# A change to a kernel

A Trainium2 kernel in raw Bass. Each change is traced through the code before it is run; then its result is given, and at the end why.

## The inputs

The reference program's inputs, by name, type and shape:

~~~text
x: float32 [8, 128, 512]
ctx_4096: float32 [8, 128, 512]
g_xattn: float32 [1]
g_ffn: float32 [1]
L0_xattn_Wq: float32 [1536, 512]
L0_xattn_Wk: float32 [384, 512]
L0_xattn_Wv: float32 [384, 512]
L0_xattn_Wo: float32 [512, 1536]
L0_ffn_gate_qweight: int32 [64, 1376]
L0_ffn_gate_scales: float32 [4, 1376]
L0_ffn_gate_qzeros: int32 [4, 172]
L0_ffn_gate_g_idx: int32 [512]
L0_ffn_up_qweight: int32 [64, 1376]
L0_ffn_up_scales: float32 [4, 1376]
L0_ffn_up_qzeros: int32 [4, 172]
L0_ffn_up_g_idx: int32 [512]
L0_ffn_down_qweight: int32 [172, 512]
L0_ffn_down_scales: float32 [10, 512]
L0_ffn_down_qzeros: int32 [10, 64]
L0_ffn_down_g_idx: int32 [1376]
~~~

## The kernel

This version passes the check below. Parts that the changes do not touch are left out, as marked.

~~~python
from contextlib import ExitStack
import concourse.bass as bass
from concourse import mybir
F32 = mybir.dt.float32
F32R = mybir.dt.float32r
I32 = mybir.dt.int32
ALU = mybir.AluOpType
ACT = mybir.ActivationFunctionType
AX = mybir.AxisListType
P = 128
BATCH, TOK, D = 8, 128, 512
HEADS, KV, HD = 16, 4, 96
GROUP = HEADS // KV
DC = D // P
PAIRS = BATCH // 2
QT = 3
TAIL = 32
INTER = 1376
NT = (INTER + P - 1) // P
LAST_N = INTER - (NT - 1) * P
SCALE = float(HD) ** -0.5
EPS = 1e-5
HIGH, LOW = 0, 1
PASSES = ((HIGH, HIGH), (HIGH, LOW), (LOW, HIGH))
PACK = 8
ZB = 2
NB = INTER // ZB
GATE_GROUPS, DOWN_GROUPS = D // P, INTER // P
UNITS = 2 * KV
PRO_STEPS = """
    k0 k1 k2 H2 H3 H0 H1 K0 q0 K1 q1 K2 q2 Q0.0 v0 Q0.1 v1 Q0.2 v2 q3 q4 q5 Z
    Q1.0 q6 q7 q8 q9 q10 q11 o6 o7 o8 o9 o10 o11 Q1.1 Q1.2 o0 o1 o2 o3 o4 o5 S8 E8 S9 R8 E9""".split()
PAIR_STEPS = """
    V0 V1 R1 V2 V3
    P0 Q2.0 S2 D0 O0 E2 R2 Q2.1
    P1 Q2.2 S3 D1 O1 E3 Y0 R3 L
    P2 Q3.0 Q3.1 S4 D2 O2 E4 Y1 R4 A
    P3 Q3.2 H0 S5 D3 O3 E5 Y2 R5
    P4 H1 H2 S6 H3 D4 O4 E6 Y3 R6
    P5 Q0.0 Q0.1 S7 D5 O5 E7 Y4 R7 Q0.2
    P6 K0 K1 D6 K2 O6 P7 Y5 O7 S8 E8 Y6 Q1.0 Q1.1 R8 Y7 Q1.2 S9 E9""".split()
LAST_STEPS = """
    V0 V1 R1 N0 V2 N1 V3
    P0 Q2.0 S2 D0 O0 E2 R2 Q2.1
    P1 Q2.2 S3 D1 O1 E3 Y0 R3 T0
    P2 Q3.0 Q3.1 S4 D2 O2 E4 Y1 R4 T1
    P3 Q3.2 S5 D3 O3 E5 Y2 R5 N2
    P4 S6 D4 O4 E6 Y3 R6 T2
    P5 S7 D5 O5 E7 Y4 R7
    P6 X0 X1 W0 Y5 X2 O6 X3 P7 G O7 Y6 W1 X4 X5 U Y7""".split()
EARLY = 6
W_EARLY = 2
def pair_steps(last):
    return LAST_STEPS if last else PAIR_STEPS
def ring_jobs(steps):
    return [s for s in steps if s[0] in "VQHKOYXkvqo"]
PRO_JOBS = len(ring_jobs(PRO_STEPS))
PRO_SPLIT = PRO_JOBS
PAIR_JOBS = len(ring_jobs(pair_steps(False)))
PAIR_SPLIT = PAIR_JOBS - UNITS
ATT_BANK = len(ring_jobs(LAST_STEPS)) % 2
ATT_SPLIT = PRO_SPLIT + (PAIRS - 1) * PAIR_SPLIT + len(ring_jobs(LAST_STEPS)) - UNITS
ATT_JOBS = PRO_JOBS + (PAIRS - 1) * PAIR_JOBS + len(ring_jobs(pair_steps(True)))
class Ring:
    def __init__(self, i, steps):
        self.jobs = ring_jobs(steps)
        self.split = [j for j in self.jobs if j[0] != "Y"]
        self.steps = steps
        if isinstance(i, int) and i < 0:
            self.first, self.first_split, self.depth = 0, 0, 4
            self.before = 0
        else:
            self.first, self.first_split = i * PAIR_JOBS + PRO_JOBS, i * PAIR_SPLIT + PRO_SPLIT
            self.depth = 2
            self.before = self.first
    def bank(self, job):
        return self.jobs.index(job) % self.depth
    def done(self, job):
        return self.first + (self.jobs.index(job) + 1)
    def slot(self, job):
        n = self.jobs.index(job)
        if isinstance(self.first, int) and self.depth == 4:
            return max(n - 3, 0)
        return self.first + (n - 1) if n else self.before
    def high(self, job):
        return self.first_split + (self.split.index(job) + 1)
def dequant_blocks(i, last):
    out = [("gate", 0, i, P), ("gate", 1, i, P), ("up", 0, i, P), ("up", 1, i, P)]
    for k in range(3):
        if last and 3 * i + k >= NT:
            continue
        rows = LAST_N if last and 3 * i + k == NT - 1 else P
        out.append(("down", 0, i * 3 + k, rows))
    return out
BLOCKS_PER_PAIR = 7
ZROWS = GATE_GROUPS * ZB
ZTAB = 2 * ZROWS + DOWN_GROUPS
def build(nc, x, ctx, g_xattn, g_ffn, Wq, Wk, Wv, Wo, gate, up, down, out):
    quant = {"gate": gate, "up": up, "down": down}
    with ExitStack() as top:
        def sem(name):
            return top.enter_context(nc.semaphore(name))
        def sbuf(stack, name, shape, dt=F32):
            return stack.enter_context(nc.sbuf_tensor(name, shape, dt))
        x1_scratch = nc.dram_tensor("x1_scratch", (BATCH, TOK, D), F32, kind="Internal").ap()
        wgu_scratch = nc.dram_tensor("wgu_scratch", (2, DC, P, INTER), F32, kind="Internal").ap()
        wo_scratch = nc.dram_tensor("wo_scratch", (KV, P, 2, QT, D), F32, kind="Internal").ap()
        wd_scratch = nc.dram_tensor("wd_scratch", (NT * P, D), F32, kind="Internal").ap()
        table_gu = nc.dram_tensor("table_gu", (2, GATE_GROUPS * ZB, 2, NB), F32, kind="Internal").ap()
        table_d = nc.dram_tensor("table_d", (DOWN_GROUPS, 2, D), F32, kind="Internal").ap()
        ps_scores = top.enter_context(nc.psum_tensor("ps_scores", [P, 2, GROUP * 256], F32))
        ps_pt = top.enter_context(nc.psum_tensor("ps_pt", [P, 2, 512], F32))
        ps_ring = top.enter_context(nc.psum_tensor("ps_ring", [P, 2, 512], F32))
        ident = sbuf(top, "ident", [P, P])
# ... lines 115 to 163 left out
        x2T = sbuf(ffn, "x2T", [P, 2, DC, BATCH * TOK], F32R)
# ... lines 165 to 183 left out
        ring_full, ring_high, ring_free = sem("ring_full"), sem("ring_high"), sem("ring_free")
        s_full, maxed, expd, recip, normed = (sem(n) for n in ("s_full", "maxed", "expd", "recip", "normed"))
        pt_full, pt_high, pt_low = sem("pt_full"), sem("pt_high"), sem("pt_low")
        xres_in, x1_out = sem("xres_in"), sem("x1_out")
        gi_chain = sem("gi_chain")
        zraw_clear, zraw_in, table_out, z_chain = (sem(n) for n in ("zraw_clear", "zraw_in", "table_out", "z_chain"))
        gathered, q_in = [sem("gathered0"), sem("gathered1")], [sem("q_in0"), sem("q_in1")]
        idx_ready, unpacked, w_ready, w_out, dq_chain = (
            sem(n) for n in ("idx_ready", "unpacked", "w_ready", "w_out", "dq_chain"))
        stage_in = [sem("stage_in0"), sem("stage_in1")]
        stage_d_in = [sem("stage_d_in0"), sem("stage_d_in1")]
        gu_high, gu_low, d_high, d_low = (sem(n) for n in ("gu_high", "gu_low", "d_high", "d_low"))
        passed_v, passed_p = sem("passed_v"), sem("passed_p")
        x1_in = [sem(f"x1_in{k}") for k in range(EARLY // 2)]
        f_stat, f_mv, f_var, f_rstd, f_ln = (sem(n) for n in ("f_stat", "f_mv", "f_var", "f_rstd", "f_ln"))
        g_full, u_full, silu_done, h_done, h_high, h_low, down_done = (
            sem(n) for n in ("g_full", "u_full", "silu_done", "h_done", "h_high", "h_low", "down_done"))
        f_y_full, f_y_free = sem("f_y_full"), sem("f_y_free")
        res_in, o_out = sem("res_in"), sem("o_out")
        block = top.enter_context(nc.Block())
        def ring_bank(n):
            return ps_ring[:, n] if n < 2 else ps_pt[:, n - 2]
        def in_rows(src, i):
            return src[bass.ds(i * 2, 2)].rearrange("b p d -> p b d")
        @block.sync
        def _(sp):
            sp.dma_start(wk_raw[0:HD], Wk[0:QT * HD].rearrange("(j p) d -> p j d", p=HD)).then_inc(wk_in, 16)
            sp.dma_start(wk_raw[HD:P], Wk[QT * HD:].rearrange("(j p) d -> p j d", p=TAIL)).then_inc(wk_in, 16)
            sp.dma_start(xin[:, 0:2, :], in_rows(x, 0)).then_inc(x_in, 16)
            sp.dma_start(xin[:, 2:4, :], in_rows(ctx, 0)).then_inc(ctx_in, 16)
# ... lines 214 to 222 left out
            def store_wo(kv, done):
                sp.wait_ge(ring_free, pro.done(f"o{kv * QT + QT - 1}"))
                sp.dma_start(wo_scratch[kv], woT[kv % 2][:].bitcast(F32)).then_inc(done, 16)
            sp.wait_ge(zraw_clear, 1)
# ... lines 227 to 241 left out
            def raw_block(i, last, k):
                name, cb, t, rows = dequant_blocks(i, last)[k]
                qw = quant[name][0]
                width, cols = (NB, INTER) if name != "down" else (D, D)
                if k >= 2:
                    sp.wait_ge(w_out, i * (BLOCKS_PER_PAIR * 16) + (k - 1) * 16)
                src = bass.AP(qw.tensor, t * (P // PACK * cols) + cb * NB, [[cols, rows // PACK], [0, PACK], [1, width]])
                sp.dma_start(dq_q[0:rows, k % 2, 0:width], src).then_inc(q_in[k % 2], 16)
            def store_block(i, last, k):
                name, cb, t, rows = dequant_blocks(i, last)[k]
                sp.wait_ge(w_ready, i * BLOCKS_PER_PAIR + (k + 1))
                if name == "down":
                    dst = wd_scratch[bass.ds(t * P, rows)]
                    sp.dma_start(dst, dq_q[0:rows, k % 2, 0:D].bitcast(F32)).then_inc(w_out, 16)
                else:
                    dst = wgu_scratch[("gate", "up").index(name)].rearrange("c p n -> (c p) n")
                    sp.dma_start(dst[bass.ds(t * P, P), cb * NB:(cb + 1) * NB], dq_q[:, k % 2].bitcast(F32)).then_inc(w_out, 16)
            def load_gu(n):
                w = P if n < NT - 1 else LAST_N
                if n >= 2:
                    sp.wait_ge(gu_low, n - 1)
                for m in range(2):
                    src = wgu_scratch[m, :, :, n * P:n * P + w].rearrange("c p n -> p c n")
                    sp.dma_start(st_gu[:, n % 2, m, :, 0:w], src).then_inc(stage_in[n % 2], 16)
            def load_d(n):
                w = P if n < NT - 1 else LAST_N
                if n >= 2:
                    sp.wait_ge(d_low, n - 1)
                sp.dma_start(st_d[0:w, n % 2], wd_scratch[n * P:n * P + w]).then_inc(stage_d_in[n % 2], 16)
            def body(i, last):
                ring = Ring(i, pair_steps(last))
                blocks = len(dequant_blocks(i, last))
                if last:
                    sp.wait_ge(ring_full, ring.first)
                    for k in range(EARLY // 2):
                        sp.dma_start(x1n[:, 2 * k:2 * k + 2], x1_scratch[2 * k:2 * k + 2].rearrange("m p d -> p m d")).then_inc(x1_in[k], 16)
                if not last:
                    sp.wait_ge(ring_full, ring.first)
                    sp.dma_start(xin[:, 0:2, :], in_rows(x, i + 1)).then_inc(x_in, 16)
                    sp.dma_start(xin[:, 2:4, :], in_rows(ctx, i + 1)).then_inc(ctx_in, 16)
                raw_block(i, last, 0)
                raw_block(i, last, 1)
                for k in range(blocks):
                    store_block(i, last, k)
                    if k + 2 < blocks:
                        raw_block(i, last, k + 2)
                    if last and k == 3:
                        load_gu(0)
                        load_gu(1)
                if last:
                    load_gu(2)
                for b in range(2):
                    sp.wait_ge(ring_free, ring.done(f"Y{UNITS - 2 + b}"))
                    sp.dma_start(x1_scratch[bass.ds(i * 2 + b, 1)].rearrange("b p d -> (b p) d"), xres[:, b]).then_inc(x1_out, 16)
                if not last:
                    sp.wait_ge(w_out, i * (BLOCKS_PER_PAIR * 16) + BLOCKS_PER_PAIR * 16)
                    sp.wait_ge(x1_out, i * 32 + 32)
                    sp.dma_start(xres[:], in_rows(x, i + 1)).then_inc(xres_in, 16)
# ... lines 300 to 307 left out
            def load_res(hf):
                sp.dma_start(res[:], x1_scratch[hf * 4:hf * 4 + 4].rearrange("m p d -> p m d")).then_inc(res_in, 16)
# ... lines 310 to 323 left out
        def _(pool):
# ... lines 325 to 331 left out
            def ln_power(n):
                pool.wait_ge(ln_var, n)
                nc.gpsimd.tensor_tensor(out=rstd[:, 0:2], in0=veps[:, 0:2], in1=neg_half[:, 0:2], op=ALU.pow).then_inc(ln_rstd, 1)
            def ffn_power(k):
                pool.wait_ge(f_var, k + 1)
                cols = slice(2 * k, 2 * k + 2)
                nc.gpsimd.tensor_tensor(out=rstd[:, cols], in0=veps[:, cols], in1=neg_half[:, cols], op=ALU.pow).then_inc(f_rstd, 1)
            def carry():
                pool.sem_inc(passed_p, 1)
            def normalise(i, u):
                pool.wait_ge(recip, i * UNITS + (u + 1))
                carry()
                for h in range(GROUP):
                    op = nc.gpsimd.tensor_scalar(probs[:, u % 2, h], probs[:, u % 2, h], rsums[:, u % 2, h:h + 1], 1.0,
                                                 ALU.mult, ALU.mult)
                op.then_inc(normed, 1)
            def gather(i, last, k):
                name, cb, t, rows = dequant_blocks(i, last)[k]
                width = NB if name != "down" else D
                table = table_d if name == "down" else table_gu.rearrange("m g t n -> (m g) t n")
                pool.wait_ge(idx_ready, i * BLOCKS_PER_PAIR + (k + 1))
                if k >= 2:
                    pool.wait_ge(w_ready, i * BLOCKS_PER_PAIR + (k - 1))
                carry()
                at = bass.IndirectOffsetOnAxis(ap=idx[0:rows, k % 2:k % 2 + 1], axis=0)
                nc.gpsimd.indirect_dma_start(dq_t[0:rows, k % 2, 0:2 * width], None, table.rearrange("g t n -> g (t n)"), at).then_inc(gathered[k % 2], 16)
            def rescale(i, last, k):
                name, cb, t, rows = dequant_blocks(i, last)[k]
                width = NB if name != "down" else D
                pool.wait_ge(unpacked, i * BLOCKS_PER_PAIR + (k + 1))
                w = dq_q[0:rows, k % 2, 0:width].bitcast(F32)
                nc.gpsimd.tensor_tensor(out=w, in0=w, in1=dq_t[0:rows, k % 2, 0:width], op=ALU.mult).then_inc(w_ready, 1)
            pool.wait_ge(const_ready, 3)
            ln_power(1)
            pool.wait_ge(table_out, 16 * 6)
            def follow(i, last, steps):
                blocks = len(dequant_blocks(i, last))
                for step in steps:
# ... lines 370 to 380 left out
            def body(i, last):
                gather(i, last, 0)
                follow(i, last, pair_steps(last))
                if not last:
                    pool.wait_ge(w_ready, i * BLOCKS_PER_PAIR + BLOCKS_PER_PAIR)
# ... lines 386 to 391 left out
        def _(act):
            act.dma_start(gates[:, 0:1], bass.AP(g_xattn.tensor, 0, [[0, P], [1, 1]])).then_inc(small_in, 16)
            act.dma_start(gates[:, 1:2], bass.AP(g_ffn.tensor, 0, [[0, P], [1, 1]])).then_inc(small_in, 16)
            act.wait_ge(gi_chain, 1)
            act.dma_start(gidx_i[:, 0:DC], gate[3].rearrange("(c p) -> p c", p=P), allow_slow_non_contiguous=True).then_inc(small_in, 16)
            act.dma_start(gidx_i[:, DC:2 * DC], up[3].rearrange("(c p) -> p c", p=P), allow_slow_non_contiguous=True).then_inc(small_in, 16)
            act.dma_start(gidx_i[:, 2 * DC:2 * DC + NT - 1],
                           down[3][0:(NT - 1) * P].rearrange("(c p) -> p c", p=P), allow_slow_non_contiguous=True).then_inc(small_in, 16)
            act.dma_start(gidx_i[0:LAST_N, 2 * DC + NT - 1:], down[3][(NT - 1) * P:].rearrange("(c p) -> p c", c=1), allow_slow_non_contiguous=True).then_inc(small_in, 16)
            def high(job_done, bank, dst, cols=512, shape=None, scale=1.0):
                act.wait_ge(ring_full, job_done)
                src = ring_bank(bank)[:, 0:cols]
                if shape:
                    src = src.rearrange(*shape[0], **shape[1])
                if isinstance(dst, list):
                    nc.scalar.activation(dst[1], src[HD:P], ACT.Copy, scale=scale)
                    dst, src = dst[0], src[0:HD]
                nc.scalar.activation(dst, src, ACT.Copy, scale=scale).then_inc(ring_high, 1)
            by_chunk = (("p (c n) -> p c n",), {"c": DC})
            def x_high(m, done, bank):
                high(done, bank, x2T[:, HIGH, :, m * P:(m + 1) * P], shape=by_chunk)
            def load_wo(kv):
                act.dma_start(woT[kv % 2][:].bitcast(F32), wo_scratch[kv]).then_inc(wo_there[kv % 2], 16)
            def split_gu(n):
                w = P if n < NT - 1 else LAST_N
                act.wait_ge(stage_in[n % 2], 32 * (n // 2 + 1))
                nc.scalar.activation(wgu[:, n, HIGH, :, :, 0:w], st_gu[:, n % 2, :, :, 0:w], ACT.Copy).then_inc(gu_high, 1)
            def follow(i, steps):
                ring = Ring(i, steps)
                def evacuate(job):
# ... lines 422 to 432 left out
                    elif job[0] == "o":
                        kv, j = int(job[1:]) // QT, int(job[1:]) % QT
                        if kv < 2 and j == 0:
                            act.wait_ge(wo_stored[kv], 16)
                        high(done, bank, woT[kv % 2][:, HIGH, j])
                    elif job[0] == "O":
                        act.wait_ge(ring_full, done)
                        o, b = ring_bank(bank)[0:HD].rearrange("p (h q) -> p h q", h=GROUP), int(job[1]) % 2
                        for j in range(QT):
                            nc.scalar.activation(oT[HD:P, b, HIGH, j], o[TAIL * j:TAIL * (j + 1), GROUP - 1], ACT.Copy)
                        nc.scalar.activation(oT[0:HD, b, HIGH], o[:, 0:QT], ACT.Copy).then_inc(ring_high, 1)
                    elif job[0] in "kvq":
                        dst, t = {"k": wkT, "v": wvT, "q": wqT}[job[0]], int(job[1:])
                        high(done, bank, dst[:, HIGH, :, t * P:(t + 1) * P], shape=by_chunk)
                    elif job[0] == "X":
                        x_high(int(job[1]), done, bank)
                    else:
                        high(done, bank, hT[:, HIGH, :, int(job[1]), :], shape=by_chunk)
                def exponentials(u):
                    act.wait_ge(maxed, i * UNITS + (u + 1))
                    for h in range(GROUP):
                        op = nc.scalar.activation(probs[:, u % 2, h], ps_scores[:, u % 2, h * 256:(h + 1) * 256], ACT.Exp,
                                                  bias=negmax[:, u % 2, h:h + 1], accum_out=sums[:, u % 2, h:h + 1])
                    op.then_inc(expd, 1)
                for step in steps:
                    if step in ring.split:
                        evacuate(step)
                    elif step[0] == "E":
                        exponentials(int(step[1]))
                        if step == "E8" and steps is PAIR_STEPS:
                            act.wait_ge(ring_full, ring.done("Y5"))
                            load_wo(0)
                    elif step[0] == "W":
                        split_gu(int(step[1]))
                    elif step == "Z":
                        act.wait_ge(small_in, 96)
                        nc.scalar.activation(tgate[:], gates[:], ACT.Tanh).then_inc(tanh_done, 1)
                    elif step[0] == "P":
                        n = int(step[1])
                        if n == 0:
                            act.wait_ge(ring_full, ring.first)
                            act.wait_ge(wo_there[1], i * 32 + 16)
                            load_wo(1)
                        elif n in (3, 5):
                            act.wait_ge(ring_full, ring.done(f"Y{n - 2}"))
                            load_wo((n + 1) // 2 % KV)
                        for t in range(2):
                            act.wait_ge(pt_full, i * (2 * UNITS) + (2 * int(step[1]) + t + 1))
                            nc.scalar.activation(pT[:, HIGH, t], ps_pt[:, t], ACT.Copy).then_inc(pt_high, 1)
            def body(i, last):
                follow(i, pair_steps(last))
# ... lines 484 to 486 left out
            body(PAIRS - 1, True)
            act.wait_ge(ring_free, ATT_JOBS)
            act.wait_ge(w_ready, BLOCKS_PER_PAIR * PAIRS - 1)
            def split_d(n):
                w = P if n < NT - 1 else LAST_N
                act.wait_ge(stage_d_in[n % 2], 16 * (n // 2 + 1))
                nc.scalar.activation(wd[0:w, n, HIGH], st_d[0:w, n % 2], ACT.Copy).then_inc(d_high, 1)
            for hf in range(2):
                for n in range(NT):
                    w, at = (P if n < NT - 1 else LAST_N), hf * NT + n
                    act.wait_ge(g_full, at + 1)
                    if at >= 2:
                        act.wait_ge(h_low, at - 1)
                    nc.scalar.activation(silu[0:w, at % 2], ps_scores[0:w, at % 2, 0:512], ACT.Silu).then_inc(silu_done, 1)
                    if hf == 0:
                        if n == 1:
                            for m in range(EARLY, BATCH):
                                x_high(m, ATT_JOBS + m - EARLY + 1, (ATT_BANK + m - EARLY) % 2)
                        split_d(n)
                    act.wait_ge(h_done, at + 1)
                    if at == NT + 1:
                        act.wait_ge(f_y_full, 4)
                    elif at >= 2:
                        act.wait_ge(down_done, at - 1 - (at > NT))
                    nc.scalar.activation(hidden[0:w, at % 2, HIGH], silu[0:w, at % 2], ACT.Copy).then_inc(h_high, 1)
                    if hf == 0 and n + W_EARLY < NT:
                        split_gu(n + W_EARLY)
        @block.vector
        def _(dve):
# ... lines 516 to 528 left out
            def layer_norm_apply(i_next):
                dve.wait_ge(ln_rstd, i_next + 1)
                for m in range(2):
                    op = nc.vector.tensor_scalar(xin[:, m], xin[:, m], mv[:, m, 0:1], rstd[:, m:m + 1], ALU.subtract, ALU.mult)
                op.then_inc(ln_done, 1)
            def low(high_done, bank, dst, hi, cols=512, shape=None, scale=None):
                dve.wait_ge(ring_high, high_done)
                src = ring_bank(bank)[:, 0:cols]
                if shape:
                    src = src.rearrange(*shape[0], **shape[1])
                def rest(dst, src, hi):
                    if scale is None:
                        return nc.vector.tensor_tensor(dst, src, hi.bitcast(F32), ALU.subtract)
                    return nc.vector.scalar_tensor_tensor(out=dst, in0=src, scalar=scale, in1=hi.bitcast(F32), op0=ALU.mult,
                                                          op1=ALU.subtract)
                if isinstance(dst, list):
                    rest(dst[1], src[HD:P], hi[1])
                    dst, hi, src = dst[0], hi[0], src[0:HD]
                rest(dst, src, hi).then_inc(ring_free, 1)
            dve.wait_ge(const_ready, 5)
            nc.vector.tensor_scalar(shift_row[:], rowno[:], PACK - 1, 2, ALU.bitwise_and, ALU.logical_shift_left).then_inc(shifts_ready, 1)
# ... lines 550 to 552 left out
            def small_work():
# ... lines 554 to 556 left out
                for cols, groups in ((slice(0, 2 * DC), GATE_GROUPS), (slice(2 * DC, 2 * DC + NT), DOWN_GROUPS)):
                    nc.vector.tensor_scalar(gneg[:, cols], gidx[:, cols], 0.0, float(groups), ALU.is_lt, ALU.mult).then_inc(gi_chain, 1)
                dve.wait_ge(gi_chain, 4)
                nc.vector.tensor_tensor(gidx[:], gidx[:], gneg[:], ALU.add).then_inc(gi_chain, 1)
                dve.wait_ge(gi_chain, 5)
                for cols, groups in ((slice(0, 2 * DC), GATE_GROUPS), (slice(2 * DC, 2 * DC + NT), DOWN_GROUPS)):
                    nc.vector.tensor_scalar(gidx[:, cols], gidx[:, cols], 0.0, float(groups - 1), ALU.max, ALU.min).then_inc(gi_chain, 1)
                dve.wait_ge(gi_chain, 7)
                dve.wait_ge(shifts_ready, 1)
# ... lines 566 to 574 left out
            def indices(i, last, k):
                name, cb, t, rows = dequant_blocks(i, last)[k]
                col = {"gate": 0, "up": DC, "down": 2 * DC}[name] + t
                split = ZB if name != "down" else 1
                cb += ZROWS if name == "up" else 0
                nc.vector.tensor_scalar(idx[:, k % 2:k % 2 + 1], gidx[:, bass.ds(col, 1)], float(split), float(cb), ALU.mult, ALU.add).then_inc(idx_ready, 1)
            def unpack(i, last, k):
                name, cb, t, rows = dequant_blocks(i, last)[k]
# ... lines 583 to 585 left out
                dve.wait_ge(q_in[k % 2], transfers)
                q = dq_q[0:rows, k % 2, 0:width]
                nc.vector.tensor_scalar(q, q, shift_row[0:rows, 0:1], PACK * 2 - 1, ALU.logical_shift_right,
                                        ALU.bitwise_and).then_inc(dq_chain, 1)
                dve.wait_ge(gathered[k % 2], transfers)
                dve.wait_ge(dq_chain, n)
                nc.vector.scalar_tensor_tensor(out=q.bitcast(F32), in0=q, scalar=1.0,
                                               in1=dq_t[0:rows, k % 2, width:2 * width].bitcast(I32), op0=ALU.subtract,
                                               op1=ALU.subtract).then_inc(unpacked, 1)
            def x_low(m, done, bank):
                cols = slice(m * P, (m + 1) * P)
                low(done, bank, x2T[:, LOW, :, cols], x2T[:, HIGH, :, cols], shape=by_chunk)
            def ffn_norm(k, rows):
                for m in range(2):
                    nc.vector.bn_stats(bn[:, 2 * k + m], rows[:, m]).then_inc(f_stat, 1)
                dve.wait_ge(f_stat, 2 * k + 2)
                for m in range(2):
                    nc.vector.bn_aggr(mv[:, 2 * k + m], bn[:, 2 * k + m]).then_inc(f_mv, 1)
                dve.wait_ge(f_mv, 2 * k + 2)
                nc.vector.tensor_scalar(veps[:, 2 * k:2 * k + 2], mv[:, 2 * k:2 * k + 2, 1], EPS, None, ALU.add).then_inc(f_var, 1)
            def ffn_norm_apply(k, rows, dst):
                dve.wait_ge(f_rstd, k + 1)
                for m in range(2):
                    op = nc.vector.tensor_scalar(dst[:, m], rows[:, m], mv[:, 2 * k + m, 0:1], rstd[:, 2 * k + m:2 * k + m + 1],
                                                 ALU.subtract, ALU.mult)
                op.then_inc(f_ln, 1)
            def split_gu(n):
                w = P if n < NT - 1 else LAST_N
                dve.wait_ge(gu_high, n + 1)
                nc.vector.tensor_tensor(wgu[:, n, LOW, :, :, 0:w], st_gu[:, n % 2, :, :, 0:w],
                                        wgu[:, n, HIGH, :, :, 0:w].bitcast(F32), ALU.subtract).then_inc(gu_low, 1)
            def follow(i, last, steps):
                ring = Ring(i, steps)
                blocks = len(dequant_blocks(i, last))
                def evacuate(job):
# ... lines 621 to 623 left out
                        def dst(part):
                            return [kT[0:HD, part, j].rearrange("p (b t s) -> p t b s", b=2, t=2),
                                    k3T[TAIL * j:TAIL * (j + 1), part].rearrange("p (b t s) -> p t b s", b=2, t=2)]
# ... lines 627 to 631 left out
                        def dst(part):
                            return [qT[q][0:HD, part, j], q3T[q][TAIL * j:TAIL * (j + 1), part]]
                        low(done, bank, dst(LOW), dst(HIGH), 2 * TOK, scale=SCALE)
                    elif job[0] == "o":
                        kv, j = int(job[1:]) // QT, int(job[1:]) % QT
                        low(done, bank, woT[kv % 2][:, LOW, j], woT[kv % 2][:, HIGH, j])
                    elif job[0] in "kvq":
                        dst, t = {"k": wkT, "v": wvT, "q": wqT}[job[0]], int(job[1:])
                        cols = slice(t * P, (t + 1) * P)
                        low(done, bank, dst[:, LOW, :, cols], dst[:, HIGH, :, cols], shape=by_chunk)
                    elif job[0] == "X":
                        x_low(int(job[1]), done, bank)
                    else:
                        low(done, bank, hT[:, LOW, :, int(job[1]), :], hT[:, HIGH, :, int(job[1]), :], shape=by_chunk)
                def maxima(u):
                    dve.wait_ge(s_full, i * UNITS + (u + 1))
                    nc.vector.tensor_reduce(negmax[:, u % 2], ps_scores[:, u % 2].rearrange("p (h s) -> p h s", h=GROUP),
                                            AX.X, ALU.max, negate=True).then_inc(maxed, 1)
                def reciprocals(u):
                    dve.wait_ge(expd, i * UNITS + (u + 1))
                    nc.vector.reciprocal(rsums[:, u % 2], sums[:, u % 2]).then_inc(recip, 1)
                def attention_out(u):
                    b = u % 2
                    dve.wait_ge(ring_high, ring.high(f"O{u}"))
                    o = ps_ring[0:HD, ring.bank(f"O{u}")].rearrange("p (h q) -> p h q", h=GROUP)
                    hi, lo = oT[:, b, HIGH].bitcast(F32), oT[:, b, LOW]
                    for j in range(QT):
                        nc.vector.tensor_tensor(lo[HD:P, j], o[TAIL * j:TAIL * (j + 1), GROUP - 1], hi[HD:P, j], ALU.subtract)
                    nc.vector.tensor_tensor(lo[0:HD], o[:, 0:QT], hi[0:HD], ALU.subtract).then_inc(ring_free, 1)
                def add_projection(u):
                    b = u % 2
                    if u < 2:
                        dve.wait_ge(xres_in, i * 16 + 16)
                    else:
                        dve.wait_ge(ring_free, ring.done(f"Y{u - 2}"))
                    dve.wait_ge(ring_full, ring.done(f"Y{u}"))
                    nc.vector.scalar_tensor_tensor(out=xres[:, b], in0=ps_ring[:, ring.bank(f"Y{u}")], scalar=tgate[:, 0:1],
                                                   in1=xres[:, b], op0=ALU.mult, op1=ALU.add).then_inc(ring_free, 1)
                for step in steps:
                    n = int(step[1]) if step[1:] else 0
# ... lines 672 to 677 left out
                    elif step[0] == "P":
                        for t in range(2):
                            dve.wait_ge(pt_high, i * (2 * UNITS) + (2 * n + t + 1))
                            nc.vector.tensor_tensor(pT[:, LOW, t], ps_pt[:, t], pT[:, HIGH, t].bitcast(F32), ALU.subtract).then_inc(pt_low, 1)
                    elif step[0] == "O":
                        attention_out(n)
# ... lines 684 to 693 left out
                    elif step == "A":
                        layer_norm_apply(i + 1)
                    elif step[0] == "N":
                        dve.wait_ge(x1_in[n], 16)
                        ffn_norm(n, x1n[:, 2 * n:2 * n + 2])
                    elif step[0] == "T":
                        ffn_norm_apply(n, x1n[:, 2 * n:2 * n + 2], x1n[:, 2 * n:2 * n + 2])
                    elif step[0] == "W":
                        split_gu(n)
            def body(i, last):
                indices(i, last, 0)
                indices(i, last, 1)
                follow(i, last, pair_steps(last))
            follow(-1, False, PRO_STEPS)
            with dve.Fori(0, PAIRS - 1, 1) as i:
                body(i, False)
            body(PAIRS - 1, True)
            dve.wait_ge(ring_free, ATT_JOBS)
            ffn_norm(BATCH // 2 - 1, xres)
            ffn_norm_apply(BATCH // 2 - 1, xres, x1n)
            def split_d(n):
                w = P if n < NT - 1 else LAST_N
                dve.wait_ge(d_high, n + 1)
                nc.vector.tensor_tensor(wd[0:w, n, LOW], st_d[0:w, n % 2], wd[0:w, n, HIGH].bitcast(F32),
                                        ALU.subtract).then_inc(d_low, 1)
            for hf in range(2):
                for n in range(NT):
                    w, at = (P if n < NT - 1 else LAST_N), hf * NT + n
                    dve.wait_ge(silu_done, at + 1)
                    dve.wait_ge(u_full, at + 1)
                    nc.vector.tensor_tensor(silu[0:w, at % 2], ps_scores[0:w, at % 2, 512:1024], silu[0:w, at % 2], ALU.mult).then_inc(h_done, 1)
                    if hf == 0:
                        if n == 1:
                            for m in range(EARLY, BATCH):
                                x_low(m, ATT_SPLIT + m - EARLY + 1, (ATT_BANK + m - EARLY) % 2)
                        split_d(n)
                    dve.wait_ge(h_high, at + 1)
                    nc.vector.tensor_tensor(hidden[0:w, at % 2, LOW], silu[0:w, at % 2],
                                            hidden[0:w, at % 2, HIGH].bitcast(F32), ALU.subtract).then_inc(h_low, 1)
                    if hf == 0 and n + W_EARLY < NT:
                        split_gu(n + W_EARLY)
                dve.wait_ge(res_in, 16 * (hf + 1))
                for m in range(4):
                    dve.wait_ge(f_y_full, hf * 4 + m + 1)
                    bank = ps_pt[:, m] if m < 2 else ps_ring[:, m - 2]
                    nc.vector.scalar_tensor_tensor(out=res[:, m], in0=bank, scalar=tgate[:, 1:2], in1=res[:, m],
                                                   op0=ALU.mult, op1=ALU.add).then_inc(f_y_free, 1)
        @block.tensor
        def _(pe):
            pe.wait_ge(const_ready, 2)
            def transpose_x(m, bank):
                pe.wait_ge(f_ln, m // 2 + 1)
                for c in range(DC):
                    op = nc.tensor.transpose(bank[:, c * P:(c + 1) * P], x1n[:, m % EARLY, c * P:(c + 1) * P], ident[:])
                return op
            def gate_or_up(hf, n, mat):
                w, at = (P if n < NT - 1 else LAST_N), hf * NT + n
                if hf == 0:
                    pe.wait_ge(gu_low, n + 1)
                if at >= 2:
                    pe.wait_ge(silu_done if mat == 0 else h_done, at - 1)
                for c in range(DC):
                    for k, (a, b) in enumerate(PASSES):
                        op = nc.tensor.matmul(ps_scores[0:w, at % 2, mat * 512:mat * 512 + 512], wgu[:, n, a, mat, c, 0:w],
                                              x2T[:, b, c, hf * 512:(hf + 1) * 512],
                                              start=(c == 0 and k == 0), stop=(c == DC - 1 and k == len(PASSES) - 1))
                op.then_inc(g_full if mat == 0 else u_full, 1)
            def follow(i, steps):
                ring = Ring(i, steps)
                def open_slot(job):
                    slot = ring.slot(job)
                    if not (isinstance(slot, int) and slot == 0):
                        pe.wait_ge(ring_free, slot)
                    return ring_bank(ring.bank(job))
                def product(dst, stationary, moving):
                    for c in range(DC):
                        for n, (a, b) in enumerate(PASSES):
                            op = nc.tensor.matmul(dst, stationary(a, c), moving(b, c), start=(c == 0 and n == 0),
                                                  stop=(c == DC - 1 and n == len(PASSES) - 1))
                    return op
                def project(job):
                    bank = open_slot(job)
                    needs = ["H0", "H1", "H2", "H3"] if job[0] == "K" or job[:2] in ("Q0", "Q1") else []
                    if steps is PRO_STEPS and job[0] == "K":
                        needs.append(f"k{job[1]}")
                    if steps is PRO_STEPS and job[0] == "Q":
                        needs.append(f"q{int(job[1]) * QT + int(job[3])}")
                    if needs:
                        pe.wait_ge(ring_free, ring.done(max(needs, key=ring.jobs.index)))
                    if job[0] == "K":
                        cols = slice(int(job[1]) * P, (int(job[1]) + 1) * P)
                        op = product(bank, lambda a, c: wkT[:, a, c, cols], lambda b, c: hT[:, b, c])
                    elif job[0] == "V":
                        m = int(job[1])
                        op = product(bank[:, 0:KV * HD], lambda a, c: hT[:, a, c, m], lambda b, c: wvT[:, b, c])
                    elif job[0] == "Q":
                        t = int(job[1]) * QT + int(job[3])
                        op = product(bank[:, 0:2 * TOK], lambda a, c: wqT[:, a, c, t * P:(t + 1) * P],
                                     lambda b, c: hT[:, b, c, 0:2])
                    elif job[0] in "kvq":
                        t = int(job[1:])
                        raw, arrived, count = {"k": (wk_raw, wk_in, 32), "v": (wv_raw, wv_in, 16), "q": (wq_raw, wq_in[t // QT % KV], 32)}[job[0]]
                        pe.wait_ge(arrived, count)
                        for c in range(DC):
                            op = nc.tensor.transpose(bank[:, c * P:(c + 1) * P], raw[:, t, c * P:(c + 1) * P], ident[:])
                    elif job[0] == "o":
                        kv, j = int(job[1:]) // QT, int(job[1:]) % QT
                        pe.wait_ge(wo_in, 16)
                        for b in range(DC):
                            at = (kv * GROUP + QT) * HD + j * TAIL - HD
                            nc.tensor.transpose(bank[:, b * P:(b + 1) * P], wo_raw[:, b, at:at + P], ident[:])
                            at = (kv * GROUP + j) * HD
                            op = nc.tensor.transpose(bank[0:HD, b * P:(b + 1) * P], wo_raw[:, b, at:at + HD], ident[:])
                    elif job[0] == "X":
                        op = transpose_x(int(job[1]), bank)
                    else:
                        m = int(job[1])
                        if m < 2:
                            pe.wait_ge(ln_done, i + 2)
                        else:
                            pe.wait_ge(ctx_in, i * 16 + 32)
                        for c in range(DC):
                            op = nc.tensor.transpose(bank[:, c * P:(c + 1) * P], xin[:, m, c * P:(c + 1) * P], ident[:])
                    op.then_inc(ring_full, 1)
                def scores(u):
                    kv, b = u // 2 % KV, u % 2
                    if u == UNITS:
                        pe.wait_ge(ring_free, ring.done("K2"))
                    elif u == 2:
                        pe.wait_ge(ring_free, ring.first)
                    elif b == 0:
                        pe.wait_ge(ring_free, ring.done(f"Q{kv}.2"))
                    q = slice(b * TOK, (b + 1) * TOK)
                    s = slice(b * 256, (b + 1) * 256)
# ... lines 828 to 834 left out
                def transpose_probs(u):
                    pe.wait_ge(normed, i * UNITS + (u + 1))
                    for t in range(2):
                        for h in range(GROUP):
                            op = nc.tensor.transpose(ps_pt[:, t, h * P:(h + 1) * P], probs[:, u % 2, h, t * P:(t + 1) * P], ident[:])
                        op.then_inc(pt_full, 1)
                def attend(u):
                    kv, b = u // 2, u % 2
                    bank = open_slot(f"O{u}")
                    if u == 0:
                        pe.wait_ge(ring_free, ring.done("V3"))
                    for t in range(2):
                        pe.wait_ge(pt_low, i * (2 * UNITS) + (2 * u + t + 1))
                        block_ = b if t == 0 else 2 + b
                        for n, (pa, pb) in enumerate(PASSES):
                            op = nc.tensor.matmul(bank[0:HD], v_sb[:, pa, block_, kv * HD:(kv + 1) * HD], pT[:, pb, t],
                                                  start=(t == 0 and n == 0), stop=(t == 1 and n == len(PASSES) - 1))
                    op.then_inc(ring_full, 1)
                def project_out(u):
                    bank = open_slot(f"Y{u}")
                    pe.wait_ge(ring_free, ring.done(f"O{u}"))
                    if u % 2 == 0:
                        kv = u // 2
                        pe.wait_ge(wo_there[kv % 2], i * 32 + (16, 32, 32, 48)[kv])
                    for j in range(QT):
                        for n, (pa, pb) in enumerate(PASSES):
                            op = nc.tensor.matmul(bank, oT[:, u % 2, pa, j], woT[u // 2 % 2][:, pb, j],
                                                  start=(j == 0 and n == 0), stop=(j == QT - 1 and n == len(PASSES) - 1))
                    op.then_inc(ring_full, 1)
                for step in steps:
                    if step in ring.split and step[0] != "O":
                        project(step)
                    elif step in ("G", "U"):
                        pe.wait_ge(ring_free, ring.done("X3"))
                        gate_or_up(0, 0, int(step == "U"))
                    elif step[0] in "SPOY":
                        {"S": scores, "P": transpose_probs, "O": attend, "Y": project_out}[step[0]](int(step[1]))
            def body(i, last):
                follow(i, pair_steps(last))
            follow(-1, PRO_STEPS)
            with pe.Fori(0, PAIRS - 1, 1) as i:
                body(i, False)
            body(PAIRS - 1, True)
            def down_tile(hf, n):
                w, at = (P if n < NT - 1 else LAST_N), hf * NT + n
                pe.wait_ge(h_low, at + 1)
                if hf == 0:
                    pe.wait_ge(d_low, n + 1)
                if n == 0:
                    if hf == 0:
                        pe.wait_ge(ring_free, ATT_JOBS + BATCH - EARLY)
                    else:
                        pe.wait_ge(f_y_free, 4)
                for m in range(4):
                    bank = ps_pt[:, m] if m < 2 else ps_ring[:, m - 2]
                    for k, (a, b) in enumerate(PASSES):
                        op = nc.tensor.matmul(bank, hidden[0:w, at % 2, a, m * P:(m + 1) * P], wd[0:w, n, b],
                                              start=(n == 0 and k == 0), stop=(n == NT - 1 and k == len(PASSES) - 1))
                    if n == NT - 1:
                        op.then_inc(f_y_full, 1)
                if n < NT - 1:
                    op.then_inc(down_done, 1)
            for hf in range(2):
                tokens = slice(hf * 512, (hf + 1) * 512)
                for n in range(NT):
                    w, at = (P if n < NT - 1 else LAST_N), hf * NT + n
                    if at > 0:
                        gate_or_up(hf, n, 0)
                        gate_or_up(hf, n, 1)
                    if at == 1:
                        for m in range(EARLY, BATCH):
                            transpose_x(m, ps_ring[:, (ATT_BANK + m - EARLY) % 2]).then_inc(ring_full, 1)
                    if at > 0:
                        down_tile((at - 1) // NT, (at - 1) % NT)
            down_tile(1, NT - 1)
_INS = ["x", "ctx_4096", "g_xattn", "g_ffn", "L0_xattn_Wq", "L0_xattn_Wk", "L0_xattn_Wv", "L0_xattn_Wo"] + [
    f"L0_ffn_{m}_{w}" for m in ("gate", "up", "down") for w in ("qweight", "scales", "qzeros", "g_idx")]
def kernel(**inputs):
    import numpy as _np
    import concourse.bacc as _bacc
    from concourse import mybir as _mybir
# ... lines 916 to 918 left out
    for name in _INS:
        a = _np.ascontiguousarray(inputs[name])
        arrays[f"in_{name}_dram"] = a
        args.append(nc.dram_tensor(f"in_{name}_dram", a.shape, _mybir.dt.from_np(a.dtype), kind="ExternalInput").ap())
    out = nc.dram_tensor("out_0_dram", (BATCH, TOK, D), F32, kind="ExternalOutput").ap()
# ... lines 924 to 927 left out
~~~

## The check

Each version is built for the chip and then run in the instruction-level simulator with its race detector on. The run must end, and the outputs must be finite and agree with the reference within bounds. A version can fail by a data race, a semaphore race, a deadlock, NaN or inf, wrong values, a read of memory that it has not written, or a refusal by the build. The simulator fills memory that was never written with NaN and refuses most reads of bytes that still belong to an earlier tile.

## Change 1, to the kernel above

~~~diff
--- before.py
+++ after.py
@@ -29,7 +29,7 @@
 UNITS = 2 * KV
 PRO_STEPS = """
     k0 k1 k2 H2 H3 H0 H1 K0 q0 K1 q1 K2 q2 Q0.0 v0 Q0.1 v1 Q0.2 v2 q3 q4 q5 Z
-    Q1.0 q6 q7 q8 q9 q10 q11 o6 o7 o8 o9 o10 o11 Q1.1 Q1.2 o0 o1 o2 o3 o4 o5 S8 E8 S9 R8 E9""".split()
+    Q1.0 q6 q7 q8 q9 q10 q11 o6 o7 o8 o9 o10 o11 Q1.1 S8 Q1.2 S9 o0 o1 o2 o3 o4 o5 E8 R8 E9""".split()
 PAIR_STEPS = """
     V0 V1 R1 V2 V3
     P0 Q2.0 S2 D0 O0 E2 R2 Q2.1
@@ -46,20 +46,18 @@
     P2 Q3.0 Q3.1 S4 D2 O2 E4 Y1 R4 T1
     P3 Q3.2 S5 D3 O3 E5 Y2 R5 N2
     P4 S6 D4 O4 E6 Y3 R6 T2
-    P5 S7 D5 O5 E7 Y4 R7
-    P6 X0 X1 W0 Y5 X2 O6 X3 P7 G O7 Y6 W1 X4 X5 U Y7""".split()
+    P5 S7 D5 O5 E7 X0 X1 R7 Y4 X2 X3
+    P6 Y5 W0 O6 P7 G Y6 O7 U X4 X5 W1 Y7""".split()
 EARLY = 6
 W_EARLY = 2
 def pair_steps(last):
     return LAST_STEPS if last else PAIR_STEPS
 def ring_jobs(steps):
-    return [s for s in steps if s[0] in "VQHKOYXkvqo"]
+    return [s for s in steps if s[0] in "VQHKOYkvqo"]
 PRO_JOBS = len(ring_jobs(PRO_STEPS))
 PRO_SPLIT = PRO_JOBS
 PAIR_JOBS = len(ring_jobs(pair_steps(False)))
 PAIR_SPLIT = PAIR_JOBS - UNITS
-ATT_BANK = len(ring_jobs(LAST_STEPS)) % 2
-ATT_SPLIT = PRO_SPLIT + (PAIRS - 1) * PAIR_SPLIT + len(ring_jobs(LAST_STEPS)) - UNITS
 ATT_JOBS = PRO_JOBS + (PAIRS - 1) * PAIR_JOBS + len(ring_jobs(pair_steps(True)))
 class Ring:
     def __init__(self, i, steps):
@@ -193,6 +191,7 @@
         stage_in = [sem("stage_in0"), sem("stage_in1")]
         stage_d_in = [sem("stage_d_in0"), sem("stage_d_in1")]
         gu_high, gu_low, d_high, d_low = (sem(n) for n in ("gu_high", "gu_low", "d_high", "d_low"))
+        xt_full, xt_high, xt_low = sem("xt_full"), sem("xt_high"), sem("xt_low")
         passed_v, passed_p = sem("passed_v"), sem("passed_p")
         x1_in = [sem(f"x1_in{k}") for k in range(EARLY // 2)]
         f_stat, f_mv, f_var, f_rstd, f_ln = (sem(n) for n in ("f_stat", "f_mv", "f_var", "f_rstd", "f_ln"))
@@ -201,6 +200,8 @@
         f_y_full, f_y_free = sem("f_y_full"), sem("f_y_free")
         res_in, o_out = sem("res_in"), sem("o_out")
         block = top.enter_context(nc.Block())
+        def x_bank(m):
+            return ps_scores[:, int(m in (4, 5)), m % 2 * 512:m % 2 * 512 + 512]
         def ring_bank(n):
             return ps_ring[:, n] if n < 2 else ps_pt[:, n - 2]
         def in_rows(src, i):
@@ -408,8 +409,10 @@
                     dst, src = dst[0], src[0:HD]
                 nc.scalar.activation(dst, src, ACT.Copy, scale=scale).then_inc(ring_high, 1)
             by_chunk = (("p (c n) -> p c n",), {"c": DC})
-            def x_high(m, done, bank):
-                high(done, bank, x2T[:, HIGH, :, m * P:(m + 1) * P], shape=by_chunk)
+            def x_high(m):
+                act.wait_ge(xt_full, m + 1)
+                nc.scalar.activation(x2T[:, HIGH, :, m * P:(m + 1) * P], x_bank(m).rearrange("p (c n) -> p c n", c=DC),
+                                     ACT.Copy).then_inc(xt_high, 1)
             def load_wo(kv):
                 act.dma_start(woT[kv % 2][:].bitcast(F32), wo_scratch[kv]).then_inc(wo_there[kv % 2], 16)
             def split_gu(n):
@@ -444,8 +447,6 @@
                     elif job[0] in "kvq":
                         dst, t = {"k": wkT, "v": wvT, "q": wqT}[job[0]], int(job[1:])
                         high(done, bank, dst[:, HIGH, :, t * P:(t + 1) * P], shape=by_chunk)
-                    elif job[0] == "X":
-                        x_high(int(job[1]), done, bank)
                     else:
                         high(done, bank, hT[:, HIGH, :, int(job[1]), :], shape=by_chunk)
                 def exponentials(u):
@@ -464,6 +465,8 @@
                             load_wo(0)
                     elif step[0] == "W":
                         split_gu(int(step[1]))
+                    elif step[0] == "X":
+                        x_high(int(step[1]))
                     elif step == "Z":
                         act.wait_ge(small_in, 96)
                         nc.scalar.activation(tgate[:], gates[:], ACT.Tanh).then_inc(tanh_done, 1)
@@ -501,7 +504,7 @@
                     if hf == 0:
                         if n == 1:
                             for m in range(EARLY, BATCH):
-                                x_high(m, ATT_JOBS + m - EARLY + 1, (ATT_BANK + m - EARLY) % 2)
+                                x_high(m)
                         split_d(n)
                     act.wait_ge(h_done, at + 1)
                     if at == NT + 1:
@@ -592,9 +595,11 @@
                 nc.vector.scalar_tensor_tensor(out=q.bitcast(F32), in0=q, scalar=1.0,
                                                in1=dq_t[0:rows, k % 2, width:2 * width].bitcast(I32), op0=ALU.subtract,
                                                op1=ALU.subtract).then_inc(unpacked, 1)
-            def x_low(m, done, bank):
+            def x_low(m):
                 cols = slice(m * P, (m + 1) * P)
-                low(done, bank, x2T[:, LOW, :, cols], x2T[:, HIGH, :, cols], shape=by_chunk)
+                dve.wait_ge(xt_high, m + 1)
+                nc.vector.tensor_tensor(x2T[:, LOW, :, cols], x_bank(m).rearrange("p (c n) -> p c n", c=DC),
+                                        x2T[:, HIGH, :, cols].bitcast(F32), ALU.subtract).then_inc(xt_low, 1)
             def ffn_norm(k, rows):
                 for m in range(2):
                     nc.vector.bn_stats(bn[:, 2 * k + m], rows[:, m]).then_inc(f_stat, 1)
@@ -639,8 +644,6 @@
                         dst, t = {"k": wkT, "v": wvT, "q": wqT}[job[0]], int(job[1:])
                         cols = slice(t * P, (t + 1) * P)
                         low(done, bank, dst[:, LOW, :, cols], dst[:, HIGH, :, cols], shape=by_chunk)
-                    elif job[0] == "X":
-                        x_low(int(job[1]), done, bank)
                     else:
                         low(done, bank, hT[:, LOW, :, int(job[1]), :], hT[:, HIGH, :, int(job[1]), :], shape=by_chunk)
                 def maxima(u):
@@ -700,6 +703,8 @@
                         ffn_norm_apply(n, x1n[:, 2 * n:2 * n + 2], x1n[:, 2 * n:2 * n + 2])
                     elif step[0] == "W":
                         split_gu(n)
+                    elif step[0] == "X":
+                        x_low(n)
             def body(i, last):
                 indices(i, last, 0)
                 indices(i, last, 1)
@@ -725,7 +730,7 @@
                     if hf == 0:
                         if n == 1:
                             for m in range(EARLY, BATCH):
-                                x_low(m, ATT_SPLIT + m - EARLY + 1, (ATT_BANK + m - EARLY) % 2)
+                                x_low(m)
                         split_d(n)
                     dve.wait_ge(h_high, at + 1)
                     nc.vector.tensor_tensor(hidden[0:w, at % 2, LOW], silu[0:w, at % 2],
@@ -741,15 +746,21 @@
         @block.tensor
         def _(pe):
             pe.wait_ge(const_ready, 2)
-            def transpose_x(m, bank):
+            def transpose_x(m):
                 pe.wait_ge(f_ln, m // 2 + 1)
+                if m in (2, 3):
+                    pe.wait_ge(xt_low, m - 1)
+                if m >= EARLY:
+                    pe.wait_ge(h_done, 1)
                 for c in range(DC):
-                    op = nc.tensor.transpose(bank[:, c * P:(c + 1) * P], x1n[:, m % EARLY, c * P:(c + 1) * P], ident[:])
-                return op
+                    op = nc.tensor.transpose(x_bank(m)[:, c * P:(c + 1) * P], x1n[:, m % EARLY, c * P:(c + 1) * P], ident[:])
+                op.then_inc(xt_full, 1)
             def gate_or_up(hf, n, mat):
                 w, at = (P if n < NT - 1 else LAST_N), hf * NT + n
                 if hf == 0:
                     pe.wait_ge(gu_low, n + 1)
+                if at < 3:
+                    pe.wait_ge(xt_low, (4, 6, 8)[at])
                 if at >= 2:
                     pe.wait_ge(silu_done if mat == 0 else h_done, at - 1)
                 for c in range(DC):
@@ -804,8 +815,6 @@
                             nc.tensor.transpose(bank[:, b * P:(b + 1) * P], wo_raw[:, b, at:at + P], ident[:])
                             at = (kv * GROUP + j) * HD
                             op = nc.tensor.transpose(bank[0:HD, b * P:(b + 1) * P], wo_raw[:, b, at:at + HD], ident[:])
-                    elif job[0] == "X":
-                        op = transpose_x(int(job[1]), bank)
                     else:
                         m = int(job[1])
                         if m < 2:
@@ -865,8 +874,9 @@
                     if step in ring.split and step[0] != "O":
                         project(step)
                     elif step in ("G", "U"):
-                        pe.wait_ge(ring_free, ring.done("X3"))
                         gate_or_up(0, 0, int(step == "U"))
+                    elif step[0] == "X":
+                        transpose_x(int(step[1]))
                     elif step[0] in "SPOY":
                         {"S": scores, "P": transpose_probs, "O": attend, "Y": project_out}[step[0]](int(step[1]))
             def body(i, last):
@@ -882,7 +892,7 @@
                     pe.wait_ge(d_low, n + 1)
                 if n == 0:
                     if hf == 0:
-                        pe.wait_ge(ring_free, ATT_JOBS + BATCH - EARLY)
+                        pe.wait_ge(ring_free, ATT_JOBS)
                     else:
                         pe.wait_ge(f_y_free, 4)
                 for m in range(4):
@@ -903,7 +913,7 @@
                         gate_or_up(hf, n, 1)
                     if at == 1:
                         for m in range(EARLY, BATCH):
-                            transpose_x(m, ps_ring[:, (ATT_BANK + m - EARLY) % 2]).then_inc(ring_full, 1)
+                            transpose_x(m)
                     if at > 0:
                         down_tile((at - 1) // NT, (at - 1) % NT)
             down_tile(1, NT - 1)
~~~

### Trace

1. Hunks in order.
- `PRO_STEPS`: S8 goes after Q1.1 and S9 after Q1.2, both before o0..o5; E8 R8 E9 stay last (ps_scores, s_full, maxed).
- `LAST_STEPS`: X0 X1 move before R7 and Y4, X2 X3 after Y4; W0 goes after Y5, Y6 before O7, X4 X5 after U, W1 after X5.
- `ring_jobs` drops "X"; ATT_BANK and ATT_SPLIT go; ATT_JOBS shrinks.
- New semaphores xt_full, xt_high, xt_low; new `x_bank(m)` in ps_scores.
- `x_high`, `x_low` and `transpose_x` use these; the follow loops get an X branch.
- `gate_or_up` gains `pe.wait_ge(xt_low, (4, 6, 8)[at])`; the G/U wait on X3's ring job goes; `down_tile` waits ATT_JOBS alone.

2. Ring numbering in the last pair. Jobs are now V0-V3 (0-3), Q2.0 4, O0 5, Q2.1 6, Q2.2 7, O1 8, Y0 9, Q3.0 10, Q3.1 11, O2 12, Y1 13, Q3.2 14, O3 15, Y2 16, O4 17, Y3 18, O5 19, Y4 20, Y5 21, O6 22, Y6 23, O7 24, Y7 25: 26 jobs. PE, ACT and DVE walk the same list, so counts and banks agree. Y5 takes bank 1 after O5 and waits `ring.done("O5")` = first+20. O6 (bank 0) waits first+21, which covers Y4. Y6 (bank 1) waits first+22 and O6's done, first+23. O7 (bank 0) waits first+23, covering O6. Y7 waits first+24 and then O7's done. Every earlier reader of a bank is covered.

3. Y6 now precedes O7. Can the tensor queue stall? Y6 needs O6's ring_free, which DVE gives in "O6 P7 G Y6 O7" before it blocks on Y6's ring_full. ACT evacuates O6 before P7. No cycle there. oT half 1 is rewritten by O7's evacuation, after ring_full of O7, later on PE than Y5, its last reader.

4. x_bank geometry. ps_scores is [P, 2, 1024] fp32, so each 512-column half is 2 KiB, one bank. m = 0, 2, 6 use slot 0 half 0; m = 1, 3, 7 slot 0 half 1; m = 4 and 5 the halves of slot 1. The transposes are fp32 into fp32 PSUM, read by ACT and DVE, which the Trainium skill's PSUM page allows; the DVE subtract has one PSUM input only.

5. X0 over scores of unit 6. Slot 0 was written by S6 and read by maxima and by E6. `transpose_x(0)` waits only on f_ln, already met at T0. Does anything hold X0 until E6 has read the bank? PE runs O5 just before, with `pe.wait_ge(pt_low, i * (2 * UNITS) + (2 * u + t + 1))` at u = 5, thus up to 12 in pair terms. DVE issues those subtracts in P5, after R6, and R6 did `dve.wait_ge(expd, i * UNITS + (u + 1))` for unit 6. So E6 has completed before pt_low reaches 12; E6 itself waited on maxed. Ordered through expd, DVE and pt_low.

6. X2 and X3 over X0 and X1. `pe.wait_ge(xt_low, m - 1)` gives 1 for m = 2 and 2 for m = 3. xt_low 1 follows DVE's read of x_bank(0), which waited xt_high 1, ACT's read. Each semaphore has one incrementing engine, in m order, and the values run to 8. No race.

7. X4 and X5 over unit 7 in slot 1. On PE they follow P7, which waits normed for unit 7; normed follows recip, recip follows expd of E7. Closed.

8. G and U. G writes slot 0 half 0, U half 1, after xt_low 4, so x_low(2) and x_low(3) are finished. They read x2T columns 0-511, tokens m = 0..3, exactly the four covered. At at = 1, slot 1 is reused after xt_low 6. X6 and X7 write slot 0 over gate and up of at = 0: `pe.wait_ge(h_done, 1)`; h_done 1 comes after DVE read the up half and after silu_done 1, so the gate half is read too. At at = 2 xt_low 8 protects both halves. hf = 1 reads m = 4..7, complete by then.

9. Deadlock around X. PE: O5 X0 X1 Y4 X2 X3 P6. ACT: O5 E7 X0 X1 X2 X3 P6. DVE: O5 X0 X1 R7 Y4 X2 X3 P6. E7 needs maxed from DVE's S7 work, which precedes X0. DVE X0 needs ACT X0, which needs PE X0. PE X2 needs DVE X0 only; DVE Y4 needs PE Y4, before X2. Nothing loops. R7 sits before Y4, so P7's normed is reachable.
G waits gu_low 1; W0 on DVE is ahead of O6 and needs SP's `load_gu(0)`, which waits on dequant block stores, the sixth unpack (D5) being already passed. `load_gu(2)` waits gu_low 1, also W0, so SP goes on to Y6 and Y7.
In the FFN, ACT at n = 1 waits xt_full 7 after silu of at = 1; PE issues X6 after up of at = 1; h_done 1 and f_ln 4 come from DVE before its n = 1 wait. PE at = 2 waits xt_low 8, which DVE gives in n = 1 before split_d(1). `down_tile(0, 0)` needs h_low 1, from n = 0. Progress holds.

10. x1n reuse. `ffn_norm_apply(BATCH // 2 - 1, xres, x1n)` overwrites x1n rows 0 and 1, read by PE X0 and X1. DVE ran x_low(0) and x_low(1) earlier, which follow xt_full 1 and 2. The removed ring accounting is replaced.

11. `down_tile` first bank use. ps_ring no longer carries X6/X7; ATT_JOBS covers Y7. ps_pt's last readers are P7's copies, before DVE's Y7 increment. Closed by ring_free.

12. Prologue S8. `pe.wait_ge(ring_free, ring.done("K2"))` gives 12, while Q0.2 is job 17, needed too. Does the earlier S8 read qT before Q0.2 is split? Q1.1 is job 35 and opens with slot max(35 - 3, 0) = 32 ≥ 18, so Q0.2 is freed before S8. Q1.2 between S8 and S9 writes the Q1 group, not Q0's. Maxima 8 and 9 use separate negmax and ps_scores slots. E8 still follows S8. The inner lines of `scores` are left out; their values depend on u, which is unchanged.

13. Aliasing of x2T. Its first write by ACT is now after E7 instead of after P6. qT and kT are last read by S7 at the latest, before X0 on PE. Newly unordered against X0 are Y4, P6 and the work just before P6's normed; placement of x2T over those is in left-out lines and gives no printed fault.

14. Weighing. The riskiest new access is X0 over the scores bank E6 reads, closed by R6's expd wait ahead of P5's pt_low. Second is the early S8, closed by Q1.1's slot 32. No printed line leaves a race, a hang or a stale read; the residual risk is the hidden placement of x2T. The forecast is a pass.

Verdict before the run: it passes the check (chance of passing: 85 in 100).

### Result

The version passed the check.

## Why change 1 passed

A near version failed with a data race:

~~~text
PsumBankConflict: PSUM bank conflict (core 0): Activation READ(ps_scores) and the earlier PE WRITE(ps_scores) both use PSUM bank 2, partitions 0-31, and nothing orders them: the earlier instruction is PE instruction #2340 and engine Activation is only synchronized with PE instructions through #2324.
Prior Instruction I-4098 :  PE Matmult out=[dt.float32@ps_scores_set+1408:[[2048, 128], [1, 128]]] in=[dt.float32@ident_set:[[128, 128], [1, 128]], dt.float32@x1n_set+384:[[3072, 128], [1, 128]]] start_tensor_calc=True stop_tensor_calc=True is_transpose=True tile_size=(128, 128) tile_position=(0, 0)  update:S[xt_full]++1
[cut]
~~~

From that version to this one:

~~~diff
--- before.py
+++ after.py
@@ -202,5 +202,5 @@
         block = top.enter_context(nc.Block())
         def x_bank(m):
-            return ps_scores[:, m // 2 % 2 if m >= 4 else 0, m % 2 * 512:m % 2 * 512 + 512]
+            return ps_scores[:, int(m in (4, 5)), m % 2 * 512:m % 2 * 512 + 512]
         def ring_bank(n):
             return ps_ring[:, n] if n < 2 else ps_pt[:, n - 2]
~~~

The easiest break is in `x_bank`, which must choose a part of ps_scores whose earlier contents have been read. X6 and X7 are issued straight after gate and up of at = 1, which fill slot 1. Their only guard for the bank is `pe.wait_ge(h_done, 1)`, met once the product of at = 0 has read slot 0. `int(m in (4, 5))` therefore keeps them in slot 0.

The near version's `m // 2 % 2 if m >= 4 else 0` gives 0 for m = 4, 5 and 1 for m = 6, 7. Its message fits X6: `ps_scores_set+1408` is 1024 + 384, slot 1, first half, bank 2, and `x1n_set+384` is row 0, the row of m = 6. Activation is synchronized through #2324. Adding the 12 up matmuls and 4 transposes gives #2340, so #2324 is the last gate matmul of at = 1. The read is likely the `ACT.Silu` of at = 1, which waits only for that gate. The message supplies the deciding rule: two engines' accesses to one bank and quadrant need an ordering.

In that version X4 and X5 would also overwrite G and U in slot 0 before their Silu and product (not run alone). Here they go to slot 1, after normed of unit 7 through P7.

On a chip. No chip run of this version is shown, and a pass in the simulator leaves that open.

The trace in hindsight. The forecast was right. Step 8 decided it: X6 and X7 write slot 0 and `h_done` 1 covers both halves; step 4 has the right slots, and step 7 closes X4 and X5. The near failure lies at X6, while step 14 called X0 the riskiest access; that X0 chain also holds on recount.

One wording is false: step 11 says "ps_pt's last readers are P7's copies", but the last are DVE's subtracts from `ps_pt[:, t]`, which also precede Y7's increment.

Step 12 partly and step 13 wholly rested on left-out lines, the inside of `scores` and the placement of x2T. The pass settles both doubts for the simulator only.

To carry over. When transposes move into PSUM banks shared with other products, evaluate the bank index for every m and match each write to a wait covering the last reader of that very bank, here `h_done` 1 with slot 0 for m = 6 and 7.
